# A change to a kernel

A Trainium2 kernel in raw Bass. Each change is traced through the code before it is run; then its result is given, and at the end why.

## The inputs

From the reference program:

~~~python
kernel_name = 'mk_xattn_seq_d2_seqx_r4_5b1a90'
~~~

The reference program's inputs, by name, type and shape:

~~~text
x: float32 [4, 1024, 320]
ctx_768: float32 [4, 64, 192]
L0_xattn_Wq: float32 [320, 320]
L0_xattn_Wk: float32 [192, 320]
L0_xattn_Wv: float32 [192, 320]
L0_xattn_Wo: float32 [320, 320]
L0_xattn_bo: float32 [320]
L1_xattn_Wq: float32 [320, 320]
L1_xattn_Wk: float32 [192, 320]
L1_xattn_Wv: float32 [192, 320]
L1_xattn_Wq_ca: float32 [4, 320]
L1_xattn_Wk_ca: float32 [192, 320]
L1_xattn_Wv_ca: float32 [192, 320]
L1_xattn_Wout: float32 [320, 320]
L1_xattn_b_out: float32 [320]
~~~

## The kernel

This version passes the check below. Parts that the changes do not touch are left out, as marked.

~~~python
from contextlib import ExitStack
import concourse.bass as bass
from concourse import mybir
F32 = mybir.dt.float32
F32R = mybir.dt.float32r
ALU = mybir.AluOpType
ACT = mybir.ActivationFunctionType
AX = mybir.AxisListType
B, S, F, C, NK = 4, 1024, 320, 192, 64
P = 128
HALF = 512
H0, D0 = 20, 16
H1, D1 = 8, 40
T = 4
K1 = NK - T
PAIRS0, PAIRS1 = H0 // 2, H1 // 2
GROUP = 4
QT = HALF // P
KT = S // P
# ... lines 20 to 22 left out
HC = H1 * C
PC = 2 * C
HT = H1 * T
CH = C // 2 + 1
# ... lines 27 to 29 left out
COMBOS = [(0, 0), (0, 1), (1, 1), (1, 2), (2, 3)]
FT = [P, P, F - 2 * P]
QS0_ROWS = 3 * 32 + H0
SLOTS = 4
class Ring:
# ... lines 35 to 40 left out
    def bank(self, *name):
        return self.banks[self.at[name] % len(self.banks)]
# ... lines 43 to 47 left out
    def wait_full(self, eng, b, *name):
        i = self.at[name]
        eng.wait_ge(self.full[i % len(self.banks)], b * self.per + (i // len(self.banks) + 1))
    def read(self, ins, *name):
        ins.then_inc(self.free[self.at[name] % len(self.banks)], 1)
    def wait_read(self, eng, b, *name):
        i = self.at[name]
        eng.wait_ge(self.free[i % len(self.banks)], b * self.per + (i // len(self.banks) + 2))
    def wait_before(self, eng, b, s, *name):
        if s:
            self.wait_read(eng, b, *name)
        else:
            eng.wait_ge(self.free[(len(self.names) - 1) % len(self.banks)], b * self.per + 1)
# ... lines 61 to 72 left out
def ring1_order():
    for s in range(2):
        yield from (("q", s, t) for t in range(3))
# ... lines 76 to 93 stand in the diff
            return ctx.enter_context(nc.sbuf_tensor(name, shape, dt))
        def sem(name):
            return ctx.enter_context(nc.semaphore(name))
# ... lines 97 to 99 left out
        CAS = sb("pCAS", [96, HC], F32R)
# ... lines 101 to 103 left out
        KB0H, KB0L = sb("pKB0H", [P, 3, 8, NK], F32R), sb("pKB0L", [P, 3, 8, NK], F32R)
        KB1H, KB1L = sb("pKB1H", [P, 3, 3, NK], F32R), sb("pKB1L", [P, 3, 3, NK], F32R)
        V0, V1 = sb("pV0", [P, F]), sb("pV1", [P, len(COMBOS), P])
# ... lines 107 to 110 left out
        bank = [ctx.enter_context(nc.psum_tensor(f"pbank{i}", [P, HALF], F32)) for i in range(4)]
        loaded, filled, read = sem("pro_loaded"), sem("pro_filled"), sem("pro_read")
        own, const_ready, zeroed = sem("pro_dve_done"), sem("pro_const_ready"), sem("pro_zeroed")
        weights_hi = sem("pro_weights_hi")
        stored, blocks_out = sem("pro_stored"), sem("pro_blocks_out")
# ... lines 116 to 119 left out
        def _(sp):
# ... lines 121 to 123 left out
            for b in range(B):
                sp.dma_start(scr["KS1"][b], zero1[:]).then_inc(stored, 16)
            sp.wait_ge(const_ready, 2)
            for b in range(B):
                sp.dma_start(scr["KS0"][b, 96:96 + H0], onesr0[:].bitcast(F32)).then_inc(stored, 16)
            sp.wait_ge(stored, 16 * 2 * B)
            for b in range(B):
# ... lines 131 to 137 stand in the diff
                        sp.dma_start(scr["KS0"][b, 32 * seg:32 * seg + 32, p, :],
                                     src[32 * j:32 * j + 32, t, 2 * j:2 * j + 2, :].bitcast(F32)
                                     .rearrange("p a k -> p (a k)")).then_inc(blocks_out, 16)
                sp.dma_start(scr["KB1"][b], KB1H[:].bitcast(F32)).then_inc(blocks_out, 16)
                for seg, src in enumerate((KB1H, KB1H, KB1L)):
                    for h in range(H1):
                        t, j = h // 3, h % 3
                        sp.dma_start(scr["KS1"][b, D1 * seg:D1 * seg + D1, h // 2, h % 2,
                                                NK * (h % 2):NK * (h % 2) + NK],
                                     src[D1 * j:D1 * j + D1, t, j, :].bitcast(F32)).then_inc(blocks_out, 16)
                sp.dma_start(scr["V0"][b], V0[:]).then_inc(blocks_out, 16)
# ... lines 149 to 156 left out
        def _(pool):
            nc.gpsimd.memset(zero1[:], 0.0).then_inc(zeroed, 1)
        @block.scalar
        def _(act):
# ... lines 161 to 165 left out
        def _(pe):
# ... lines 167 to 262 left out
def layers(nc, a, scr, w, out):
    with ExitStack() as ctx:
        def sb(name, shape, dt=F32):
            return ctx.enter_context(nc.sbuf_tensor(name, shape, dt))
        def sem(name):
            return ctx.enter_context(nc.semaphore(name))
        bank = [ctx.enter_context(nc.psum_tensor(f"bank{i}", [P, HALF], F32)) for i in range(8)]
        R0 = Ring(ring0_order(), bank[0:3], [sem(f"l0_bank{i}_full") for i in range(3)],
                  [sem(f"l0_bank{i}_read") for i in range(3)])
        R1 = Ring(ring1_order(), bank[4:7], [sem(f"l1_bank{i}_full") for i in range(3)],
                  [sem(f"l1_bank{i}_read") for i in range(3)])
        sums0, sums1 = bank[3], bank[7]
        WqH, WqL, WoH, WoL, W1H, W1L, W2H, W2L, EX = (
            w[k] for k in ("Wq0H", "Wq0L", "Wo0H", "Wo0L", "W1H", "W1L", "W2H", "W2L", "EX"))
        bo0, bo1 = sb("bo0_sb", [P, 3]), sb("bo1_sb", [P, 3])
# ... lines 278 to 284 stand in the diff
        KS1 = sb("KS1_sb", [P, PAIRS1, 2, P], F32R)
        V1 = sb("V1_sb", [P, len(COMBOS), P])
# ... lines 287 to 292 stand in the diff
        QS0 = sb("QS0", [QS0_ROWS, 2 * GROUP, HALF], F32R)
        nmax0 = sb("nmax0", [P, QT, H0])
        nmaxT0 = sb("nmaxT0", [H0, HALF], F32R)
        P0 = sb("P0", [P, SLOTS, HALF])
        rec0 = sb("rec0", [P, P])
        x1T = sb("x1T", [P, 3, S])
        X1H, X1L = sb("X1H", [P, 3, HALF], F32R), sb("X1L", [P, 3, HALF], F32R)
        q1H, q1L = sb("q1H", [P, 3, HALF], F32R), sb("q1L", [P, 3, HALF])
# ... lines 301 to 306 left out
        GS = sb("GS", [97, S], F32R)
        X1N = sb("X1N", [P, KT, H1, D1 + 1])
        cmax2, cmax = sb("cmax2", [P, HC // P, 2]), sb("cmax", [P, HC // P])
        cmaxT = sb("cmaxT", [HC // P, P], F32R)
        PCA = P1
# ... lines 312 to 318 stand in the diff
        P3S = X1H
        const_here, const_set = sem("const_here"), sem("const_set")
        pack0_here, pack1_here, x_here = sem("pack0_here"), sem("pack1_here"), [sem(f"x_here{s}") for s in range(2)]
# ... lines 322 to 327 stand in the diff
        o1_hi, o1_lo = sem("o1_hi"), sem("o1_lo")
        cmax_ready, cas_here, pca_used = sem("cmax_ready"), sem("cas_here"), sem("pca_used")
        dve_ca, act_ca, out_done = sem("dve_ca"), sem("act_ca"), sem("out_done")
# ... lines 331 to 336 left out
        ACT_CA = PAIRS1 + 2 + 1
        with nc.Block() as first:
# ... lines 339 to 351 stand in the diff
                sp.dma_start(dst[:], a[k]).then_inc(const_here, 16)
            def load_queries0(b, s, t):
                if t == 2:
                    R0.wait_read(sp, b, "sT", s, GROUP - 1)
                else:
                    R0.wait_read(sp, b, "q", s, t)
                for p in pairs_of(t):
                    j = p - GROUP * t
                    for seg, src in enumerate((q0H, q0L, q0H)):
                        sp.dma_start(QS0[32 * seg:32 * seg + 32, GROUP * (t % 2) + j].bitcast(F32),
                                     src[32 * j:32 * j + 32, t].bitcast(F32)).then_inc(qs0_here[t], 16)
            def load_maxima0(t):
                n, g = len(pairs_of(t)), GROUP * (t % 2)
                sp.dma_start(QS0[96:96 + H0, g:g + n].bitcast(F32),
                             nmaxT0[:].bitcast(F32).unsqueeze(1).to_broadcast([H0, n, HALF])).then_inc(qs0_here[t], 16)
            def load_queries1(b, s, p):
                if p >= 2:
                    R1.wait_read(sp, b, "sT", s, p - 2)
                for i in range(2):
                    t, j = (2 * p + i) // 3, (2 * p + i) % 3
                    for seg, src in enumerate((q1H, q1L, q1H)):
                        sp.dma_start(QS1[D1 * seg:D1 * seg + D1, p % 2, i].bitcast(F32),
                                     src[D1 * j:D1 * j + D1, t].bitcast(F32)).then_inc(qs1_here[p], 16)
# ... lines 375 to 414 stand in the diff
            nc.gpsimd.memset(GS[96:97].bitcast(F32), 1.0).then_inc(const_set, 1)
            pool.wait_ge(const_set, 1)
            nc.gpsimd.memset(X1N[:], 1.0).then_inc(const_set, 1)
# ... lines 418 to 452 stand in the diff
                u = b * 2 + s
                for t in range(3):
                    act.wait_ge(sums0_done, u * 4 + t + 1)
                    for p in pairs_of(t):
                        R0.wait_full(act, b, "sT", s, p)
                        R0.read(nc.scalar.activation(P0[:, p % SLOTS], R0.bank("sT", s, p)[:], ACT.Exp, scale=SCALE0),
# ... lines 459 to 472 stand in the diff
                    act.wait_ge(qs1_here[p], u * (16 * QG1) + 1)
                act.wait_ge(gs_here, u * 48 + 1)
                for t in range(3):
                    R1.wait_full(act, b, "q", s, t)
                    nc.scalar.copy(q1H[0:MQ1[t], t], R1.bank("q", s, t)[0:MQ1[t]]).then_inc(q1_hi, 1)
                for qt in range(QT):
                    R1.wait_full(act, b, "xn", s, qt)
# ... lines 480 to 504 stand in the diff
                        R1.wait_full(act, b, "csT", p, kt)
                        R1.read(nc.scalar.activation(PCA[:, n % SLOTS, 0:PC], R1.bank("csT", p, kt)[:, 0:PC], ACT.Exp,
                                                     scale=SCALE1), "csT", p, kt)
# ... lines 508 to 513 stand in the diff
                    nc.scalar.copy(hsT[:, c, 0:2], bk[:, 0:2]).then_inc(act_ca, 1)
# ... lines 515 to 543 stand in the diff
                        for t in range(2):
                            qt = 2 * qp + i
                            R0.wait_full(dve, b, "max", s, qt, t)
# ... lines 547 to 555 left out
            def normalize0(b, s):
# ... lines 557 to 560 left out
                for c in range(QT):
# ... lines 562 to 568 left out
                    ins = nc.vector.tensor_tensor(o, o, rec.rearrange("p (t c) -> p t c", t=3), ALU.mult)
# ... lines 570 to 573 left out
                for t in range(3):
                    dve.wait_ge(o0_hi, u * 3 + (t + 1))
# ... lines 576 to 586 stand in the diff
                    .then_inc(x1_lo, 1)
                nc.vector.tensor_tensor(X1H[64:P, 2], x1T[64:P, 2, half(s)], X1H[64:P, 2].bitcast(F32), ALU.subtract)\
                    .then_inc(x1_lo, 1)
                for t in range(3):
                    dve.wait_ge(q1_hi, u * 3 + (t + 1))
# ... lines 592 to 604 stand in the diff
                R1.wait_read(dve, b, "pv", s, 2)
                r = ROWS1[0]
                for c in range(QT):
# ... lines 608 to 614 left out
                    ins = nc.vector.tensor_tensor(o, o, rec.rearrange("p (t c) -> p t c", t=3), ALU.mult)
# ... lines 616 to 619 left out
                for t in range(3):
                    r = ROWS1[t]
# ... lines 622 to 634 stand in the diff
                        R1.read(nc.vector.tensor_reduce(cmax2[:, m, s:s + 1], R1.bank("cmax", m, s)[:], axis=AX.X,
# ... lines 636 to 641 stand in the diff
                    done[0] += 1
                    dve.wait_ge(dve_ca, b * DVE_CA + done[0])
# ... lines 644 to 659 left out
                pf = p3[:].rearrange("p c h t -> p c (h t)")
                link(nc.vector.tensor_copy(P3[:, :, 0], pf))
# ... lines 662 to 681 stand in the diff
            pe.wait_ge(const_set, 3)
            def products(ring, b, name, rows, parts, cols=HALF):
                ring.wait_free(pe, b, *name)
                for i, (lhsT, rhs) in enumerate(parts):
                    last = nc.tensor.matmul(ring.bank(*name)[0:rows, 0:cols], lhsT, rhs, start=(i == 0),
                                            stop=(i == len(parts) - 1))
                ring.filled(last, *name)
# ... lines 689 to 699 stand in the diff
                    for i in range(2):
# ... lines 701 to 713 stand in the diff
                for qt in range(QT):
                    last = nc.tensor.transpose(R0.bank("maxT", s)[0:H0, P * qt:P * qt + P], nmax0[:, qt], ident[:])
                R0.filled(last, "maxT", s)
            def attend0(b, s):
                u = b * 2 + s
                pe.wait_ge(sums0_read, u * 2 + 1)
                for t in range(3):
                    pe.wait_ge(qs0_here[t], u * (16 * QG0[t]) + 16 * QG0[t] + 1)
                    for p in pairs_of(t):
                        products(R0, b, ("sT", s, p), P, [(KS0[:, p], QS0[:, GROUP * (t % 2) + p - GROUP * t])])
                    for p in pairs_of(t):
                        R0.wait_read(pe, b, "sT", s, p)
                    R0.wait_free(pe, b, "pv", s, t)
                    for j in range(GROUP):
                        p = GROUP * t + j % len(pairs_of(t))
                        last = nc.tensor.matmul(R0.bank("pv", s, t)[32 * j:32 * j + 32], V0[:, 32 * p:32 * p + 32],
                                                P0[:, p % SLOTS], start=True, stop=True)
                    R0.filled(last, "pv", s, t)
                    for p in pairs_of(t):
                        for c in range(QT):
                            last = nc.tensor.matmul(sums0[32 * c:32 * c + 32, 0:P], OH0[:, p],
# ... lines 735 to 741 stand in the diff
                    if c < QT - 1:
                        R0.wait_free(pe, b, "rec", s, c)
                        dst = R0.bank("rec", s, c)[:, 0:3 * P]
                    else:
                        dst = sums0[:, P:4 * P]
                    for t in range(3):
                        last = nc.tensor.matmul(dst[:, P * t:P * t + P], E0[32 * c:32 * c + H0, P * t:P * t + P],
                                                rec0[32 * c:32 * c + H0], start=True, stop=True)
                    if c < QT - 1:
# ... lines 751 to 760 stand in the diff
                    products(R1, b, ("q", s, t), MQ1[t],
                             split_parts(W1H, W1L, X1H, X1L, slice(120 * t, 120 * t + MQ1[t])))
                for qt in range(QT):
                    R1.wait_free(pe, b, "xn", s, qt)
                    for t in range(3):
                        r = FT[t]
# ... lines 767 to 772 stand in the diff
                    R1.wait_free(pe, b, "max", s, qt)
# ... lines 774 to 781 left out
                R1.wait_free(pe, b, "maxT", s)
# ... lines 783 to 793 stand in the diff
                    r = ROWS1[t]
                    products(R1, b, ("pv", s, t), r, [(V1[:, i, 0:r], P1[:, p]) for i, (tt, p) in enumerate(COMBOS)
                                                      if tt == t])
                pe.wait_ge(sums1_read, b * USES1 + 2 * s + 1)
                for p in range(PAIRS1):
                    for c in range(QT):
# ... lines 800 to 805 stand in the diff
                    if c < QT - 1:
                        R1.wait_free(pe, b, "rec", s, c)
                        dst = R1.bank("rec", s, c)[0:r, 0:3 * P]
                    else:
                        dst = sums1[0:r, P:4 * P]
# ... lines 811 to 813 left out
                    if c < QT - 1:
# ... lines 815 to 834 stand in the diff
                    if kt == 0:
                        pe.wait_ge(sums1_read, b * USES1 + (4 + p) + 1)
                    R1.wait_read(pe, b, "csT", p, kt)
                    for i in range(2):
                        last = nc.tensor.matmul(sums1[64 * i:64 * i + D1 + 1, 0:C], X1N[:, kt, 2 * p + i],
# ... lines 840 to 852 stand in the diff
                    for p in range(PAIRS1):
                        last = nc.tensor.transpose(R1.bank("cnat", c)[0:CH, P * p:P * p + P],
# ... lines 855 to 866 left out
                for c in range(2):
                    R1.wait_read(pe, b, "cnT", c)
                    for t in range(3):
                        r = FT[t]
# ... lines 871 to 894 stand in the diff
        w = {}
        for k, n in (("Wq0", F), ("Wo0", 3 * P), ("W1", 368), ("W2", F)):
            for part in "HL":
                w[k + part] = ctx.enter_context(nc.sbuf_tensor(f"{k}{part}", [P, 3, n], F32R))
# ... lines 899 to 912 left out
def shape_constants():
# ... lines 914 to 916 left out
    part = np.arange(P)
# ... lines 918 to 990 left out
    wo = host(L0_xattn_Wo)
# ... lines 992 to 1017 left out
~~~

## The check

Each version is built for the chip and then run in the instruction-level simulator with its race detector on. The run must end, and the outputs must be finite and agree with the reference within bounds. A version can fail by a data race, a semaphore race, a deadlock, NaN or inf, wrong values, a read of memory that it has not written, or a refusal by the build. The simulator fills memory that was never written with NaN and refuses most reads of bytes that still belong to an earlier tile.

## Change 1, to the kernel above

~~~diff
--- before.py
+++ after.py
@@ -76,18 +76,28 @@
         yield from (("xn", s, qt) for qt in range(QT))
         yield from (("max", s, qt) for qt in range(QT))
         yield ("maxT", s)
+        if s == 1:
+            yield from (("cmax", m, i) for m in range(HC // P) for i in range(2))
         yield from (("sT", s, p) for p in range(PAIRS1))
+        if s == 1:
+            yield ("cmaxT",)
         yield from (("pv", s, t) for t in range(3))
         yield from (("rec", s, t) for t in range(3))
         yield from (("wo", s, t) for t in range(3))
-    yield from (("cmax", m, s) for m in range(HC // P) for s in range(2))
-    yield ("cmaxT",)
     yield from (("csT", p, kt) for p in range(PAIRS1) for kt in range(KT))
     yield from (("cnat", c) for c in range(2))
     yield from (("cnT", c) for c in range(2))
     yield ("cs3",)
     yield from (("cexp", s) for s in range(2))
     yield from (("fin", s, t) for s in range(2) for t in range(3))
+LAYER0 = [("load0", 0)] + [(k, s) for s in range(2)
+                           for k in ("project0", "maxima0", "attend0", "normalize0", "output0")]
+BOTH = [("handover", 0), ("load0", 0), ("project1", 0), ("project0", 0), ("maxima1", 0), ("maxima0", 0),
+        ("scores1", 0), ("attend0", 0), ("values1", 0), ("normalize0", 0), ("normalize1", 0), ("output0", 0),
+        ("output1", 0), ("project1", 1), ("project0", 1), ("maxima1", 1), ("channel_maxima", 0), ("maxima0", 1),
+        ("scores1", 1), ("channel_shift", 0), ("attend0", 1), ("values1", 1), ("normalize0", 1), ("normalize1", 1),
+        ("output0", 1), ("output1", 1), ("channel_values", 0), ("channel_values", 1), ("tokens", 0),
+        ("spread", 0), ("final", 0), ("final", 1)]
 def prologue(nc, a, scr, w):
     with ExitStack() as ctx:
         def sb(name, shape, dt=F32):
@@ -131,7 +141,7 @@
                 sp.dma_start(scr["KS1"][b, 3 * D1:P], onesr1[:].bitcast(F32)).then_inc(stored, 16)
             for b in range(B):
                 sp.wait_ge(read, 15 + 3 * (b + 1))
-                sp.dma_start(scr["KB0"][b], KB0H[:].bitcast(F32)).then_inc(blocks_out, 16)
+                sp.dma_start(scr["KB0"][b], KB0H[:].bitcast(F32).rearrange("p t h k -> p (t h) k")[:, 0:H0]).then_inc(blocks_out, 16)
                 for seg, src in enumerate((KB0H, KB0H, KB0L)):
                     for p in range(PAIRS0):
                         t, j = p // GROUP, p % GROUP
@@ -278,7 +288,7 @@
         ident = sb("ident_sb", [P, P])
         OH0, OH1 = sb("OH0_sb", [P, PAIRS0, 32]), sb("OH1_sb", [P, PAIRS1, 32])
         E0, E1 = sb("E0_sb", [P, 3 * P]), sb("E1_sb", [P, 3 * P])
-        KB0 = sb("KB0_sb", [P, 3, 8, NK], F32R)
+        KB0 = sb("KB0_sb", [P, H0, NK], F32R)
         KS0 = sb("KS0_sb", [QS0_ROWS, PAIRS0, P], F32R)
         V0 = sb("V0_sb", [P, F])
         KB1 = sb("KB1_sb", [P, 3, 3, NK], F32R)
@@ -287,6 +297,7 @@
         A3 = sb("A3_sb", [P, 3, HT])
         VW = sb("VW_sb", [96, F], F32R)
         CAS = sb("CAS_sb", [97, HC], F32R)
+        X = sb("X_sb", [P, 3, S])
         XH, XL = sb("XH", [P, 3, HALF], F32R), sb("XL", [P, 2, HALF], F32R)
         q0H, q0L = sb("q0H", [P, 3, HALF], F32R), sb("q0L", [P, 3, HALF])
         o0 = q0L
@@ -312,7 +323,7 @@
         CO = sb("CO", [P, PAIRS1, C])
         crec = sb("crec", [CH, 2, H1])
         hs = sb("hs", [CH, 2, H1, D1])
-        hsT = sb("hsT", [P, 2, 3, CH])
+        hsT = q1L[:, 0:2, 0:3 * CH].rearrange("p c (t n) -> p c t n", t=3)
         m3, s3, r3 = sb("m3", [CH, 2, H1]), sb("s3", [CH, 2, H1]), sb("r3", [CH, 2, H1])
         d3, e3, p3 = sb("d3", [CH, 2, H1, T]), sb("e3", [CH, 2, H1, T]), sb("p3", [CH, 2, H1, T])
         P3 = sb("P3", [CH, 2, 3, HT], F32R)
@@ -322,6 +333,7 @@
         x_hi, x_lo, q0_hi = sem("x_hi"), sem("x_lo"), sem("q0_hi")
         qs0_here = [sem(f"qs0_here{t}") for t in range(3)]
         sums0_done, sums0_read, o0_hi, o0_lo = sem("sums0_done"), sem("sums0_read"), sem("o0_hi"), sem("o0_lo")
+        x1_here = sem("x1_here")
         x1_hi, x1_lo, q1_hi = sem("x1_hi"), sem("x1_lo"), sem("q1_hi")
         gs_here, qs1_here = sem("gs_here"), [sem(f"qs1_here{i}") for i in range(PAIRS1)]
         sums1_done, sums1_read = sem("sums1_done"), sem("sums1_read")
@@ -339,13 +351,29 @@
             @first.sync
             def _(sp):
                 for x in R0.free + R1.free + qs0_here + qs1_here + [gs_here, sums0_read, sums0_done, sums1_read,
-                                                                    pca_used, out_done]:
+                                                                    pca_used, out_done, x1_here]:
                     sp.sem_inc(x, 1)
         block = ctx.enter_context(nc.Block())
+        def pairs_of_part(part):
+            return range(2 * part, 2 * part + 2)
         def pairs_of(t):
             return range(GROUP * t, min(GROUP * t + GROUP, PAIRS0))
         def half(s):
             return slice(s * HALF, (s + 1) * HALF)
+        def scratch(k, b):
+            return scr[k][bass.ds(b, 1)].squeeze(0)
+        def run(eng, steps):
+            def go(name, b, s):
+                if name in steps:
+                    steps[name](b, s)
+            for name, s in LAYER0:
+                go(name, 0, s)
+            with eng.Fori(0, B - 1) as b:
+                for name, s in BOTH:
+                    go(name, b + 1 if name.endswith("0") else b, s)
+            for name, s in BOTH:
+                if not name.endswith("0"):
+                    go(name, B - 1, s)
         @block.sync
         def _(sp):
             for dst, k in consts:
@@ -375,40 +403,48 @@
             def load_maxima1(p):
                 sp.dma_start(QS1[3 * D1:P, p % 2].bitcast(F32),
                              nmaxT1[:].bitcast(F32).unsqueeze(1).to_broadcast([H1, 2, HALF])).then_inc(qs1_here[p], 16)
-            with sp.Fori(0, B) as b:
-                for s in range(2):
-                    load_queries0(b, s, 0)
-                    load_queries0(b, s, 1)
-                    R0.wait_read(sp, b, "maxT", s)
-                    load_maxima0(0)
-                    load_maxima0(1)
-                    load_queries0(b, s, 2)
-                    load_maxima0(2)
+            def project0(b, s):
+                load_queries0(b, s, 0)
+                load_queries0(b, s, 1)
+            def maxima0(b, s):
+                R0.wait_read(sp, b, "maxT", s)
+                load_maxima0(0)
+                load_maxima0(1)
+            def attend0(b, s):
+                load_queries0(b, s, 2)
+                load_maxima0(2)
+            def handover(b, _):
                 R1.wait_before(sp, b, 0)
                 for dst, k in ((KB1, "KB1"), (KS1, "KS1"), (V1, "V1"), (A3, "A3"), (VW, "VW")):
                     d = dst[:] if k in ("V1", "A3") else dst[:].bitcast(F32)
-                    sp.dma_start(d, scr[k][bass.ds(b, 1)].squeeze(0)).then_inc(pack1_here, 16)
-                sp.dma_start(CAS[0:96].bitcast(F32), scr["CAS"][bass.ds(b, 1)].squeeze(0)).then_inc(pack1_here, 16)
-                for s in range(2):
-                    R1.wait_read(sp, b, "q", s, 2)
-                    for seg, src in enumerate((q1H, q1L, q1H)):
-                        sp.dma_start(GS[HT * seg:HT * seg + HT, half(s)].bitcast(F32),
-                                     src[96:P, 2].bitcast(F32)).then_inc(gs_here, 16)
-                    load_queries1(b, s, 0)
-                    load_queries1(b, s, 1)
-                    R1.wait_read(sp, b, "maxT", s)
-                    load_maxima1(0)
-                    load_maxima1(1)
-                    for p in range(2, PAIRS1):
-                        load_queries1(b, s, p)
-                        load_maxima1(p)
+                    sp.dma_start(d, scratch(k, b)).then_inc(pack1_here, 16)
+                sp.dma_start(CAS[0:96].bitcast(F32), scratch("CAS", b)).then_inc(pack1_here, 16)
+            def project1(b, s):
+                R1.wait_read(sp, b, "q", s, 2)
+                for seg, src in enumerate((q1H, q1L, q1H)):
+                    sp.dma_start(GS[HT * seg:HT * seg + HT, half(s)].bitcast(F32),
+                                 src[96:P, 2].bitcast(F32)).then_inc(gs_here, 16)
+                load_queries1(b, s, 0)
+                load_queries1(b, s, 1)
+            def maxima1(b, s):
+                R1.wait_read(sp, b, "maxT", s)
+                load_maxima1(0)
+                load_maxima1(1)
+            def scores1(b, s):
+                for p in range(2, PAIRS1):
+                    load_queries1(b, s, p)
+                    load_maxima1(p)
+            def channel_shift(b, _):
                 R1.wait_read(sp, b, "cmaxT")
                 sp.dma_start(CAS[96:97].bitcast(F32), cmaxT[:].bitcast(F32)).then_inc(cas_here, 16)
-                for s in range(2):
-                    R1.wait_read(sp, b, "fin", s, 2)
-                    cols = bass.ds(b * S + s * HALF, HALF)
-                    sp.dma_start(out[:, 0:2, cols], x1T[:, 0:2, half(s)]).then_inc(out_done, 16)
-                    sp.dma_start(out[0:FT[2], 2, cols], x1T[0:FT[2], 2, half(s)]).then_inc(out_done, 16)
+            def final(b, s):
+                R1.wait_read(sp, b, "fin", s, 2)
+                cols = bass.ds(b * S + s * HALF, HALF)
+                sp.dma_start(out[:, 0:2, cols], x1T[:, 0:2, half(s)]).then_inc(out_done, 16)
+                sp.dma_start(out[0:FT[2], 2, cols], x1T[0:FT[2], 2, half(s)]).then_inc(out_done, 16)
+            run(sp, {"project0": project0, "maxima0": maxima0, "attend0": attend0, "handover": handover,
+                     "project1": project1, "maxima1": maxima1, "scores1": scores1, "channel_shift": channel_shift,
+                     "final": final})
             sp.wait_ge(out_done, B * 16 * 4 + 1)
         @block.gpsimd
         def _(pool):
@@ -418,35 +454,37 @@
             pool.wait_ge(const_set, 2)
             nc.gpsimd.memset(CO[:], 0.0).then_inc(const_set, 1)
             pool.wait_ge(const_set, 3)
-            with pool.Fori(0, B) as b:
-                R0.wait_before(pool, b, 0)
-                pool.wait_ge(out_done, b * (16 * 4) + 1)
+            def load0(b, _):
+                pool.wait_ge(x1_here, b * 2 + 1)
                 for s in range(2):
-                    pool.dma_start(x1T[:, :, half(s)], a["xT"][:, :, bass.ds(b * S + s * HALF, HALF)]).then_inc(x_here[s], 16)
+                    pool.dma_start(X[:, :, half(s)], a["xT"][:, :, bass.ds(b * S + s * HALF, HALF)])\
+                        .then_inc(x_here[s], 16)
                 for dst, k in ((KB0, "KB0"), (KS0, "KS0")):
-                    pool.dma_start(dst[:].bitcast(F32), scr[k][bass.ds(b, 1)].squeeze(0)).then_inc(pack0_here, 16)
-                pool.dma_start(V0[:], scr["V0"][bass.ds(b, 1)].squeeze(0)).then_inc(pack0_here, 16)
-                for s in range(2):
-                    if s:
-                        pool.wait_ge(x_lo, b * 4 + 2)
-                    pool.wait_ge(x_hi, b * 2 + (s + 1))
-                    nc.gpsimd.tensor_tensor(XL[:], x1T[:, 0:2, half(s)], XH[:, 0:2].bitcast(F32), ALU.subtract)\
-                        .then_inc(x_lo, 1)
-                    pool.wait_ge(x_lo, b * 4 + (2 * s + 1))
-                    nc.gpsimd.tensor_tensor(XH[64:P, 2], x1T[64:P, 2, half(s)], XH[64:P, 2].bitcast(F32), ALU.subtract)\
-                        .then_inc(x_lo, 1)
+                    pool.dma_start(dst[:].bitcast(F32), scratch(k, b)).then_inc(pack0_here, 16)
+                pool.dma_start(V0[:], scratch("V0", b)).then_inc(pack0_here, 16)
+            def project0(b, s):
+                pool.wait_ge(x_hi, b * 2 + (s + 1))
+                if s:
+                    pool.wait_ge(x_lo, b * 4 + 2)
+                nc.gpsimd.tensor_tensor(XL[:], X[:, 0:2, half(s)], XH[:, 0:2].bitcast(F32), ALU.subtract)\
+                    .then_inc(x_lo, 1)
+                pool.wait_ge(x_lo, b * 4 + (2 * s + 1))
+                nc.gpsimd.tensor_tensor(XH[64:P, 2], X[64:P, 2, half(s)], XH[64:P, 2].bitcast(F32), ALU.subtract)\
+                    .then_inc(x_lo, 1)
+            run(pool, {"load0": load0, "project0": project0})
         @block.scalar
         def _(act):
             act.wait_ge(const_set, 3)
-            def queries0(b, s):
+            def project0(b, s):
                 u = b * 2 + s
                 act.wait_ge(x_here[s], b * 16 + 16)
                 R0.wait_before(act, b, s, "wo", 0, 2)
-                nc.scalar.copy(XH[:], x1T[:, :, half(s)]).then_inc(x_hi, 1)
+                nc.scalar.copy(XH[:], X[:, :, half(s)]).then_inc(x_hi, 1)
                 for t in range(3):
                     act.wait_ge(qs0_here[t], u * (16 * QG0[t]) + 1)
                     R0.wait_full(act, b, "q", s, t)
                     nc.scalar.copy(q0H[0:FT[t], t], R0.bank("q", s, t)[0:FT[t]]).then_inc(q0_hi, 1)
+            def maxima0(b, s):
                 R0.wait_full(act, b, "maxT", s)
                 R0.read(nc.scalar.copy(nmaxT0[:], R0.bank("maxT", s)[0:H0]), "maxT", s)
             def attend0(b, s):
@@ -459,14 +497,18 @@
                                 "sT", s, p)
                     R0.wait_full(act, b, "pv", s, t)
                     R0.read(nc.scalar.copy(o0[:, t], R0.bank("pv", s, t)[:]), "pv", s, t)
-            def split0(b, s):
+            def normalize0(b, s):
                 act.wait_ge(sums0_read, (b * 2 + s) * 2 + 2 + 1)
                 for t in range(3):
                     nc.scalar.copy(XH[:, t], o0[:, t]).then_inc(o0_hi, 1)
-            def queries1(b, s):
-                u = b * 2 + s
-                for t in range(3):
-                    R0.wait_read(act, b, "wo", s, t)
+            def handover(b, _):
+                act.wait_ge(out_done, b * (16 * 4) + 1)
+                for s in range(2):
+                    R0.wait_read(act, b, "wo", s, 2)
+                    nc.scalar.copy(x1T[:, :, half(s)], X[:, :, half(s)]).then_inc(x1_here, 1)
+            def project1(b, s):
+                u = b * 2 + s
+                act.wait_ge(x1_here, b * 2 + 3)
                 R1.wait_before(act, b, s, "wo", 0, 2)
                 nc.scalar.copy(X1H[:], x1T[:, :, half(s)]).then_inc(x1_hi, 1)
                 for p in range(PAIRS1):
@@ -480,25 +522,29 @@
                     R1.read(nc.scalar.copy(X1N[:, s * QT + qt, :, 0:D1],
                                            R1.bank("xn", s, qt)[:, 0:F].rearrange("p (h d) -> p h d", h=H1)),
                             "xn", s, qt)
+            def maxima1(b, s):
                 R1.wait_full(act, b, "maxT", s)
                 R1.read(nc.scalar.copy(nmaxT1[:], R1.bank("maxT", s)[0:H1]), "maxT", s)
-            def attend1(b, s):
-                u = b * 2 + s
+            def scores1(b, s):
                 R1.wait_before(act, b, s, "wo", 0, 2)
                 for p in range(PAIRS1):
                     R1.wait_full(act, b, "sT", s, p)
                     R1.read(nc.scalar.activation(P1[:, p], R1.bank("sT", s, p)[:], ACT.Exp, scale=SCALE1), "sT", s, p)
+            def values1(b, s):
+                u = b * 2 + s
                 act.wait_ge(gs_here, u * 48 + 48 + 1)
                 for t in range(3):
                     R1.wait_full(act, b, "pv", s, t)
                     R1.read(nc.scalar.copy(o1[0:ROWS1[t], t], R1.bank("pv", s, t)[0:ROWS1[t]]), "pv", s, t)
+            def normalize1(b, s):
                 act.wait_ge(sums1_read, b * USES1 + (2 * s + 2) + 1)
                 for t in range(3):
                     nc.scalar.copy(X1H[0:ROWS1[t], t], o1[0:ROWS1[t], t]).then_inc(o1_hi, 1)
-            def channels(b):
+            def channel_shift(b, _):
                 R1.wait_full(act, b, "cmaxT")
                 R1.read(nc.scalar.copy(cmaxT[:], R1.bank("cmaxT")[0:HC // P, 0:P]), "cmaxT")
-                for p in range(PAIRS1):
+            def channel_values(b, part):
+                for p in pairs_of_part(part):
                     for kt in range(KT):
                         n = p * KT + kt
                         act.wait_ge(pca_used, b * (PAIRS1 * KT) + max(n - SLOTS + 1, 0) + 1)
@@ -508,6 +554,7 @@
                     act.wait_ge(pca_used, b * (PAIRS1 * KT) + KT * (p + 1) + 1)
                     nc.scalar.copy(CO[0:D1 + 1, p], sums1[0:D1 + 1, 0:C]).then_inc(act_ca, 1)
                     nc.scalar.copy(CO[64:64 + D1 + 1, p], sums1[64:64 + D1 + 1, 0:C]).then_inc(sums1_read, 1)
+            def tokens(b, _):
                 for c in range(2):
                     R1.wait_full(act, b, "cnT", c)
                     bk = R1.bank("cnT", c)[:, 0:3 * CH].rearrange("p (t c) -> p t c", t=3)
@@ -515,29 +562,26 @@
                     R1.read(nc.scalar.copy(hsT[0:FT[2], c, 2], bk[0:FT[2], 2]), "cnT", c)
                 R1.wait_read(act, b, "cs3")
                 nc.scalar.activation(e3[:], d3[:], ACT.Exp, scale=SCALE1).then_inc(act_ca, 1)
+            def spread(b, _):
                 for s in range(2):
                     R1.wait_full(act, b, "cexp", s)
                     R1.read(nc.scalar.copy(P3S[0:96, s], R1.bank("cexp", s)[0:96]), "cexp", s)
-            with act.Fori(0, B) as b:
-                for s in range(2):
-                    queries0(b, s)
-                    attend0(b, s)
-                    split0(b, s)
-                for s in range(2):
-                    queries1(b, s)
-                    attend1(b, s)
-                channels(b)
+            run(act, {"handover": handover, "project0": project0, "maxima0": maxima0, "attend0": attend0, "normalize0": normalize0,
+                      "project1": project1, "maxima1": maxima1, "scores1": scores1, "values1": values1,
+                      "normalize1": normalize1, "channel_shift": channel_shift, "channel_values": channel_values,
+                      "tokens": tokens, "spread": spread})
         @block.vector
         def _(dve):
             dve.wait_ge(const_here, 16 * len(consts))
             dve.wait_ge(const_set, 3)
-            def queries0(b, s):
+            def project0(b, s):
                 u = b * 2 + s
                 for t in range(3):
                     dve.wait_ge(q0_hi, u * 3 + (t + 1))
                     r = FT[t]
                     R0.read(nc.vector.tensor_tensor(q0L[0:r, t].bitcast(F32R), R0.bank("q", s, t)[0:r], q0H[0:r, t].bitcast(F32),
                                                     ALU.subtract), "q", s, t)
+            def maxima0(b, s):
                 R0.wait_before(dve, b, s, "maxT", 0)
                 for qp in range(QT // 2):
                     for i in range(2):
@@ -576,11 +620,13 @@
                     dst = XL[:, t] if t < 2 else XH[64:P, 2]
                     r = slice(0, P) if t < 2 else slice(64, P)
                     nc.vector.tensor_tensor(dst, o0[r, t], XH[r, t].bitcast(F32), ALU.subtract).then_inc(o0_lo, 1)
+            def output0(b, s):
                 for t in range(3):
                     R0.wait_full(dve, b, "wo", s, t)
-                    R0.read(nc.vector.scalar_tensor_tensor(x1T[:, t, half(s)], R0.bank("wo", s, t)[:], bo0[:, t:t + 1],
-                                                           x1T[:, t, half(s)], ALU.add, ALU.add), "wo", s, t)
-            def queries1(b, s):
+                    x = X[:, t, half(s)]
+                    R0.read(nc.vector.scalar_tensor_tensor(x, R0.bank("wo", s, t)[:], bo0[:, t:t + 1], x, ALU.add,
+                                                           ALU.add), "wo", s, t)
+            def project1(b, s):
                 u = b * 2 + s
                 dve.wait_ge(x1_hi, u + 1)
                 nc.vector.tensor_tensor(X1L[:, 0:2], x1T[:, 0:2, half(s)], X1H[:, 0:2].bitcast(F32), ALU.subtract)\
@@ -592,13 +638,14 @@
                     r = MQ1[t]
                     R1.read(nc.vector.tensor_tensor(q1L[0:r, t].bitcast(F32R), R1.bank("q", s, t)[0:r], q1H[0:r, t].bitcast(F32),
                                                     ALU.subtract), "q", s, t)
+            def maxima1(b, s):
                 R1.wait_before(dve, b, s, "maxT", 0)
                 for qt in range(QT):
                     R1.wait_full(dve, b, "max", s, qt)
                     R1.read(nc.vector.tensor_reduce(
                         nmax1[:, qt], R1.bank("max", s, qt)[:].rearrange("p (h k) -> p h k", k=NK)[:, :, 0:K1],
                         axis=AX.X, op=ALU.max, negate=True), "max", s, qt)
-            def attend1(b, s):
+            def normalize1(b, s):
                 u = b * 2 + s
                 dve.wait_ge(sums1_done, u * 2 + 1)
                 nc.vector.reciprocal(rec1[:], sums1[:, 0:P]).then_inc(sums1_read, 1)
@@ -622,13 +669,14 @@
                     dve.wait_ge(o1_hi, u * 3 + (t + 1))
                     nc.vector.tensor_tensor(X1L[0:r, t], o1[0:r, t], X1H[0:r, t].bitcast(F32), ALU.subtract)\
                         .then_inc(o1_lo, 1)
+            def output1(b, s):
                 for t in range(3):
                     r = FT[t]
                     R1.wait_full(dve, b, "wo", s, t)
                     x = x1T[0:r, t, half(s)]
                     R1.read(nc.vector.scalar_tensor_tensor(x, R1.bank("wo", s, t)[0:r], bo1[0:r, t:t + 1], x, ALU.add,
                                                            ALU.add), "wo", s, t)
-            def channels(b):
+            def channel_maxima(b, _):
                 for m in range(HC // P):
                     for s in range(2):
                         R1.wait_full(dve, b, "cmax", m, s)
@@ -636,6 +684,7 @@
                                                         op=ALU.max), "cmax", m, s)
                 R1.wait_read(dve, b, "cmax", HC // P - 1, 1)
                 nc.vector.tensor_reduce(cmax[:], cmax2[:], axis=AX.X, op=ALU.max, negate=True).then_inc(cmax_ready, 1)
+            def tokens(b, _):
                 done = [0]
                 def link(ins):
                     ins.then_inc(dve_ca, 1)
@@ -662,20 +711,15 @@
                 link(nc.vector.tensor_copy(P3[:, :, 2], pf))
                 link(nc.vector.tensor_tensor(P3[:, :, 1], pf, P3[:, :, 0].bitcast(F32), ALU.subtract))
                 assert done[0] == DVE_CA
-                for s in range(2):
-                    for t in range(3):
-                        r = FT[t]
-                        x = x1T[0:r, t, half(s)]
-                        R1.wait_full(dve, b, "fin", s, t)
-                        R1.read(nc.vector.tensor_tensor(x, R1.bank("fin", s, t)[0:r], x, ALU.add), "fin", s, t)
-            with dve.Fori(0, B) as b:
-                for s in range(2):
-                    queries0(b, s)
-                    normalize0(b, s)
-                for s in range(2):
-                    queries1(b, s)
-                    attend1(b, s)
-                channels(b)
+            def final(b, s):
+                for t in range(3):
+                    r = FT[t]
+                    x = x1T[0:r, t, half(s)]
+                    R1.wait_full(dve, b, "fin", s, t)
+                    R1.read(nc.vector.tensor_tensor(x, R1.bank("fin", s, t)[0:r], x, ALU.add), "fin", s, t)
+            run(dve, {"project0": project0, "maxima0": maxima0, "normalize0": normalize0, "output0": output0,
+                      "project1": project1, "maxima1": maxima1, "normalize1": normalize1, "output1": output1,
+                      "channel_maxima": channel_maxima, "tokens": tokens, "final": final})
         @block.tensor
         def _(pe):
             pe.wait_ge(const_here, 16 * len(consts))
@@ -689,11 +733,13 @@
             def split_parts(WH, WL, XH, XL, m):
                 return ([(WH[:, k, m], XH[:, k]) for k in range(3)] + [(WH[:, k, m], XL[:, k]) for k in range(2)]
                         + [(WL[:, k, m], XH[:, k]) for k in range(2)] + [(WL[0:64, 2, m], XH[0:64, 2])])
-            def scores0(b, s):
+            def project0(b, s):
                 u = b * 2 + s
                 pe.wait_ge(x_lo, u * 2 + 2)
                 for t in range(3):
                     products(R0, b, ("q", s, t), FT[t], split_parts(WqH, WqL, XH, XL, slice(P * t, P * t + FT[t])))
+            def maxima0(b, s):
+                u = b * 2 + s
                 pe.wait_ge(q0_hi, u * 3 + 3)
                 pe.wait_ge(pack0_here, b * 48 + 48)
                 for qp in range(QT // 2):
@@ -701,13 +747,13 @@
                         qt = 2 * qp + i
                         for t in range(2):
                             products(R0, b, ("max", s, qt, t), P,
-                                     [(q0H[:, t, P * qt:P * qt + P], KB0[:, t].rearrange("p h k -> p (h k)"))])
+                                     [(q0H[:, t, P * qt:P * qt + P], KB0[:, 8 * t:8 * t + 8].rearrange("p h k -> p (h k)"))])
                     R0.wait_free(pe, b, "max2", s, qp)
                     for i in range(2):
                         qt = 2 * qp + i
                         last = nc.tensor.matmul(R0.bank("max2", s, qp)[:, 256 * i:256 * i + 256],
                                                 q0H[0:64, 2, P * qt:P * qt + P],
-                                                KB0[0:64, 2, 0:4].rearrange("p h k -> p (h k)"), start=True, stop=True)
+                                                KB0[0:64, 16:H0].rearrange("p h k -> p (h k)"), start=True, stop=True)
                     R0.filled(last, "max2", s, qp)
                 R0.wait_read(pe, b, "max2", s, QT // 2 - 1)
                 R0.wait_free(pe, b, "maxT", s)
@@ -735,7 +781,7 @@
                                                     P0[:, p % SLOTS, P * c:P * c + P], start=(p == 0),
                                                     stop=(p == PAIRS0 - 1))
                     last.then_inc(sums0_done, 1)
-            def output0(b, s):
+            def normalize0(b, s):
                 u = b * 2 + s
                 pe.wait_ge(sums0_read, u * 2 + 1 + 1)
                 for c in range(QT):
@@ -751,10 +797,12 @@
                         R0.filled(last, "rec", s, c)
                     else:
                         last.then_inc(sums0_done, 1)
+            def output0(b, s):
+                u = b * 2 + s
                 pe.wait_ge(o0_lo, u * 3 + 3)
                 for t in range(3):
                     products(R0, b, ("wo", s, t), P, split_parts(WoH, WoL, XH, XL, slice(P * t, P * t + P)))
-            def scores1(b, s):
+            def project1(b, s):
                 u = b * 2 + s
                 pe.wait_ge(x1_lo, u * 2 + 2)
                 for t in range(3):
@@ -767,6 +815,8 @@
                         last = nc.tensor.transpose(R1.bank("xn", s, qt)[:, P * t:P * t + r],
                                                    x1T[0:r, t, s * HALF + P * qt:s * HALF + P * qt + P], ident[0:r, 0:r])
                     R1.filled(last, "xn", s, qt)
+            def maxima1(b, s):
+                u = b * 2 + s
                 pe.wait_ge(q1_hi, u * 3 + 3)
                 pe.wait_ge(pack1_here, b * 96 + 96)
                 for qt in range(QT):
@@ -783,11 +833,12 @@
                 for qt in range(QT):
                     last = nc.tensor.transpose(R1.bank("maxT", s)[0:H1, P * qt:P * qt + P], nmax1[:, qt], ident[:])
                 R1.filled(last, "maxT", s)
-            def attend1(b, s):
+            def scores1(b, s):
                 u = b * 2 + s
                 for p in range(PAIRS1):
                     pe.wait_ge(qs1_here[p], u * (16 * QG1) + 16 * QG1 + 1)
                     products(R1, b, ("sT", s, p), P, [(KS1[:, p, i], QS1[:, p % 2, i]) for i in range(2)])
+            def values1(b, s):
                 for p in range(PAIRS1):
                     R1.wait_read(pe, b, "sT", s, p)
                 for t in range(3):
@@ -800,6 +851,7 @@
                         last = nc.tensor.matmul(sums1[32 * c:32 * c + 32, 0:P], OH1[:, p], P1[:, p, P * c:P * c + P],
                                                 start=(p == 0), stop=(p == PAIRS1 - 1))
                 last.then_inc(sums1_done, 1)
+            def normalize1(b, s):
                 pe.wait_ge(sums1_read, b * USES1 + (2 * s + 1) + 1)
                 r = ROWS1[0]
                 for c in range(QT):
@@ -815,20 +867,24 @@
                         R1.filled(last, "rec", s, c)
                     else:
                         last.then_inc(sums1_done, 1)
+            def output1(b, s):
+                u = b * 2 + s
                 pe.wait_ge(o1_lo, u * 3 + 3)
                 for t in range(3):
                     m = slice(P * t, P * t + FT[t])
                     parts = [(W[0:ROWS1[k], k, m], X[0:ROWS1[k], k]) for W, X in
                              ((W2H, X1H), (W2H, X1L), (W2L, X1H)) for k in range(3)]
                     products(R1, b, ("wo", s, t), FT[t], parts)
-            def channels(b):
+            def channel_maxima(b, _):
                 pe.wait_ge(gs_here, b * 96 + 96 + 1)
                 for m in range(HC // P):
                     for s in range(2):
                         products(R1, b, ("cmax", m, s), P, [(CAS[0:HT, P * m:P * m + P], GS[0:HT, half(s)])])
+            def channel_shift(b, _):
                 pe.wait_ge(cmax_ready, b + 1)
                 R1.wait_free(pe, b, "cmaxT")
                 R1.filled(nc.tensor.transpose(R1.bank("cmaxT")[0:HC // P, 0:P], cmax[:], ident[:]), "cmaxT")
+            def channel_values(b, part):
                 pe.wait_ge(cas_here, b * 16 + 16)
                 def values(p, kt):
                     n = p * KT + kt
@@ -840,13 +896,14 @@
                                                 PCA[:, n % SLOTS, C * i:C * i + C], start=(kt == 0),
                                                 stop=(kt == KT - 1))
                     last.then_inc(pca_used, 1)
-                steps = [(p, kt) for p in range(PAIRS1) for kt in range(KT)]
+                steps = [(p, kt) for p in pairs_of_part(part) for kt in range(KT)]
                 for n, (p, kt) in enumerate(steps):
                     products(R1, b, ("csT", p, kt), P, [(GS[:, P * kt:P * kt + P], CAS[:, PC * p:PC * p + PC])], PC)
                     if n >= 2:
                         values(*steps[n - 2])
                 values(*steps[-2])
                 values(*steps[-1])
+            def tokens(b, _):
                 pe.wait_ge(sums1_read, b * USES1 + USES1 + 1)
                 for c in range(2):
                     R1.wait_free(pe, b, "cnat", c)
@@ -871,24 +928,21 @@
                         last = nc.tensor.matmul(R1.bank("cs3")[0:CH, HT * c:HT * c + HT], hsT[0:r, c, t], A3[0:r, t],
                                                 start=(t == 0), stop=(t == 2))
                 R1.filled(last, "cs3")
+            def spread(b, _):
                 pe.wait_ge(dve_ca, b * DVE_CA + DVE_CA)
                 for s in range(2):
                     products(R1, b, ("cexp", s), 96, [(P3[:, s].rearrange("p g k -> p (g k)"), EX[:, s])])
-                for s in range(2):
-                    R1.wait_read(pe, b, "cexp", s)
-                    for t in range(3):
-                        products(R1, b, ("fin", s, t), FT[t], [(VW[:, P * t:P * t + FT[t]], P3S[0:96, s])])
-            with pe.Fori(0, B) as b:
-                for s in range(2):
-                    scores0(b, s)
-                    attend0(b, s)
-                    output0(b, s)
-                for s in range(2):
-                    scores1(b, s)
-                    attend1(b, s)
-                channels(b)
+            def final(b, s):
+                R1.wait_read(pe, b, "cexp", s)
+                for t in range(3):
+                    products(R1, b, ("fin", s, t), FT[t], [(VW[:, P * t:P * t + FT[t]], P3S[0:96, s])])
+            run(pe, {"project0": project0, "maxima0": maxima0, "attend0": attend0, "normalize0": normalize0,
+                     "output0": output0, "project1": project1, "maxima1": maxima1, "scores1": scores1,
+                     "values1": values1, "normalize1": normalize1, "output1": output1,
+                     "channel_maxima": channel_maxima, "channel_shift": channel_shift,
+                     "channel_values": channel_values, "tokens": tokens, "spread": spread, "final": final})
 def program(nc, a, out):
-    shapes = {"KB0": [P, 3, 8, NK], "KS0": [QS0_ROWS, PAIRS0, P], "V0": [P, F], "KB1": [P, 3, 3, NK],
+    shapes = {"KB0": [P, H0, NK], "KS0": [QS0_ROWS, PAIRS0, P], "V0": [P, F], "KB1": [P, 3, 3, NK],
               "KS1": [P, PAIRS1, 2, P], "V1": [P, len(COMBOS), P], "A3": [P, 3, HT], "VW": [96, F], "CAS": [96, HC]}
     scr = {k: nc.dram_tensor(f"scratch_{k}", [B] + s, F32, kind="Internal").ap() for k, s in shapes.items()}
     with ExitStack() as ctx:
~~~

### Trace

1. Hunks in order.
- Ring 1 order: `cmax` (24 names) moves before `sT` of s=1 and `cmaxT` after it. `LAYER0` and `BOTH` are added.
- Prologue: the KB0 store takes 20 flattened heads, and the scratch shape becomes [P,20,64].
- SBUF: KB0 becomes [P,20,64], X [P,3,1024] is new, and hsT becomes a view of q1L.
- Semaphore `x1_here` is new and starts at 1. `run` interleaves layer 0 of b+1 with layer 1 of b.
- SP, Pool, ACT, DVE and PE bodies are cut into named steps. Layer 0 uses X. ACT `handover` copies X to x1T.
- `channel_values` splits into two parts, and `final` is per s.

2. Ring 1 against PE issue order. PE runs maxima1(1), channel_maxima, scores1(1), channel_shift, values1(1). The names run max, maxT, cmax, sT, cmaxT, pv, which matches. The total is 2·25+24+1+32+2+2+1+2+6 = 120, or 40 per bank, so banks do not shift between batches. The last name, index 119, is in bank slot 2, where `wait_before` looks.

3. Ring 0 is banks 0–2 with sums in 3; ring 1 is 4–6 with sums in 7. Interleaving the layers puts no two engines in one bank beyond what each ring already orders.

4. `x1_here` values. `load0(b)` waits `b * 2 + 1`: for b=0 the initial 1; for b=1, 3, which is handover(0)'s two copies; for b=3, 7. `project1` waits `b * 2 + 3`: 3 for b=0, 9 for b=3, where handover runs in the tail. Total 9. All increments come from ACT.

5. Can the DMA into X for b+1 overtake a user of X for b? Handover waits `"wo", s, 2`, so DVE's last update is complete. t=0 and t=1 are earlier on DVE, whose queue is strict FIFO according to the Trainium skill's PSUM page. Pool's and ACT's earlier reads of X fed the q products before that. The same chain puts PE's reads of KB0, KS0 and V0 before their reload, since wo is later in PE's order.

6. Can handover overwrite x1T too soon? `act.wait_ge(out_done, b * (16 * 4) + 1)` asks for all four stores of each earlier batch, full counts. DVE's final update and PE's xn transposes precede those stores. For b=0 the value 1 is there. ACT reads x1T in project1 only after `x1_here`; DVE follows `x1_hi`, PE follows `x1_lo`.

7. X initial contents: the DMA writes `X[:, :, half(s)]` over all 128 partitions, both halves, before ACT's `x_here[s]` wait. Pool reads X after `x_hi`, which implies that load. XH is rewritten at s=0 after `wait_before`, meaning wo(1,2) of the previous batch was read, and PE had finished XH and XL.

8. hsT over q1L: 3·97 = 291 columns of the 512, in planes 0 and 1. Earlier readers are the DMAs into QS1 and whatever o1 is, its definition left out. ACT writes hsT after `cnT` is full. PE reached cnT after waiting `qs1_here` for all pairs and `o1_lo`. The GS copy reads plane 2, not in the view. The next writer is project1(b+1), after the next handover, which waits for the stores of b; these follow `fin`, hence PE's cs3 matmuls. PE reads hsT rows 0:FT[t], the rows ACT writes for t=2 (`hsT[0:FT[2], c, 2]`) and for t=0,1.

9. KB0 indexing: (t h) flattening gives heads 0–7, 8–15, 16–19. The operand `8 * t:8 * t + 8` has 8·64 = 512 columns, one bank; `16:H0` has 256. Store and load shapes agree at [128,20,64].

10. Early cmax: does it have its inputs? PE waited `pack1_here` in maxima1(0) and waits `gs_here, b * 96 + 96 + 1`, both halves. SP issued those in project1(1), gated on q reads only. DVE drains cmax in its matching step, so 24 fills over three banks move on. The cmax write is followed by `cmax_ready`, which PE awaits after scores1(1).
CAS row 96 is rewritten after cmaxT is read; cmax uses rows 0:32 only, and the previous batch's csT reads precede it on PE.

11. Could the five queues form a cycle? Each walks the same `BOTH` list, so a cycle across steps needs a step that waits for a later one. SP attend0 waits sT(3), which PE fills in attend0 from t=0, already loaded. SP scores1 waits sT(p-2), filled from pairs 0 and 1 loaded by project1 and maxima1. ACT project0(b+1,1) waits wo(0,2), output0(b+1,0), earlier. ACT project0 waits `qs0_here` of the previous half, issued in an earlier attend0. Pool's load0(b+1) needs only handover(b), which ACT meets first. None points forward.

12. channel_values split. Part 0 covers n=0..15, with values(14) and values(15) flushed; ACT's copy of p=1 waits pca_used 17, which the flush supplies. In part 1, values(2,0) waits sums1_read `4+2+1`, met by that copy. In mid-part, product 9 needs csT 6 read, and ACT reads through 7 before it waits for eight values. ACT writes PCA, which is P1, only after a csT is full, and PE is then past pv and sums.

13. P3S is X1H: spread writes it after output1's reads on PE, and project1(b+1) waits the last fin. nmaxT0, nmaxT1, q0H and q1H are guarded by the `qs0_here`, `qs1_here` and (for q1H) `gs_here` waits that remain in project0 and project1. GS is rewritten after q(b+1,0,2), when PE has left csT(b).

14. Space grows by 12288 − 1024 − 2328 = 8936 B. A byte sum:
- Weights 33408, EX as 4096, constants, idents and E 4888, layer packs 28288: 70680 (the weights and EX are included).
- Correction, adding the packs singly: KB0 5120, KS0 5120, V0 1280, KB1 2304, KS1 4096, V1 2560, A3 384, VW 1280, CAS 6144 = 28288, so 37504+4888+28288 = 70680. The bo pair adds 24 and OH0, OH1, ident, E0, E1 make 5376, so the sum is 71192.
- X 12288, XH/XL 10240, q0 12288, QS0 16384, nmax0/nmaxT0 2368, P0 8192, rec0 512: 133464.
- x1T, X1, q1 36864, then QS1, nmax1, nmaxT1, P1, rec1 estimated at 19072: 189400.
- GS 4096, X1N 10496, cmax group 656, CO 3072, hs/crec/small/P3 4352: 212072.
The SBUF page gives about 208 KiB. It fits by roughly 750 B, with the EX and left-out lines estimated. Without the KB0 and hsT savings it would not. Padding of the few small tiles is tens of bytes.

15. Names: the printed pieces that use `u` define it again (among them PE maxima0, output0, maxima1, scores1, output1; ACT values1; DVE normalize1). A few bodies run into left-out lines and cannot be checked. The comprehension variable `X` in output1 is local to it. Static b and `b + 1` both fit `bass.ds` and the linear wait values.

16. Weighing: no unordered access, forward wait or bad index was found. The riskiest new access is the reload of X and x1T across batches, closed by `pool.wait_ge(x1_here, b * 2 + 1)` and handover's `out_done` wait. The remaining risk is the narrow SBUF margin and hidden lines. The forecast is a pass.

Verdict before the run: it passes the check (chance of passing: 82 in 100).

### Result

The version passed the check.

## Why change 1 passed

A near version deadlocked:

~~~text
DeadlockException: Deadlock detected!
simulate(): machine quiescent with 13 timeline(s) still parked — deadlock:
  Core 0: ACT waits for PE, PE waits for ACT.
  The program has branches, so an instruction said to be still to come may never run.
  Core 0: ACT is stuck at I-1555 (Activation, kernel.py:531): l1_bank1_full (Sem116) is 20 and must be >= 22. PE I-3201 (Matmult, kernel.py:729) adds 1 on each pass of its loop, and PE is stuck in that loop at I-3867; 79 more instructions would add to it.
[cut]
~~~

From that version to this one:

~~~diff
--- before.py
+++ after.py
@@ -79,6 +79,7 @@
         if s == 1:
             yield from (("cmax", m, i) for m in range(HC // P) for i in range(2))
+        yield from (("sT", s, p) for p in range(PAIRS1))
+        if s == 1:
             yield ("cmaxT",)
-        yield from (("sT", s, p) for p in range(PAIRS1))
         yield from (("pv", s, t) for t in range(3))
         yield from (("rec", s, t) for t in range(3))
~~~

The weakest point is Ring 1. Each name's place in `ring1_order` fixes its bank and its count, so within each bank that order must equal PE's issue order and the readers' order. `BOTH` puts `("scores1", 1)` before `("channel_shift", 0)`, and the passing order yields `sT` before `cmaxT`: at s=1, `sT` is 61 to 64 and `cmaxT` is 65.

The near version yields `cmaxT` first. It then holds 61 (bank slot 1, fill 21), and `sT` takes 62 to 65. The third, p=2, is 64: slot 1, and `wait_full` asks for 64 // 3 + 1 = 22 in batch 0. The message agrees: `l1_bank1_full` is 20 and must be >= 22. The 20 are indices 1, 4 … 58.

Fill 21 is the `cmaxT` transpose, which PE issues only in `channel_shift`, after `scores1`. PE, stuck at I-3867, is likely in `wait_free` for that `sT`, whose body is left out, waiting for the `cmaxT` read. ACT does that read only after its four `sT` reads, so each waits for the other.

The rule comes from the code, and the message confirms it. A chip run was not made, but the same circular semaphore waits would stand there.

The trace in hindsight. The forecast was right. Step 2 decided it: it matched PE's cmax, `sT`, `cmaxT`, pv to the ring order, and 120 names give 40 per bank. Step 11's search for forward waits supports it.

Step 4 is false in "All increments come from ACT": the initial 1 is SP's `sp.sem_inc(x, 1)`, and ACT adds the other eight of nine. Step 10 is false in "SP issued those in project1(1)" for both halves: the s=0 copies are issued in project1(0). Step 11 is false in "issued in an earlier attend0" for t=0 and t=1: SP issues those copies in `project0` and `maxima0`, and only those for t=2 in `attend0`; all are still earlier steps.

The byte sum recounts to 212072, leaving roughly 750, but EX and the 19072 are estimates over left-out lines. The pass settles the doubt about space. Ring 0's order in steps 7 and 11 and `wait_free` also rested on left-out lines.

To carry over. When a change interleaves steps over a ring whose bank and count come from a name's position, list the names in the producer's issue order and in each reader's order, and compare both with the ring order around every moved name.
